# A change to a kernel

A Trainium2 kernel in raw Bass for eight cores. Each change is traced through the code before it is run; then its result is given, and at the end why.

## The inputs

The reference program's inputs, by name, type and shape, before any split over the cores:

~~~text
x: float32 [32, 128, 160]
ctx_2048: float32 [32, 128, 256]
L0_xattn_a1_wq: float32 [160, 1280]
L0_xattn_a1_wk: float32 [160, 1280]
L0_xattn_a1_wv: float32 [160, 1280]
L0_xattn_a1_wo: float32 [1280, 160]
L0_xattn_a1_bo: float32 [160]
L0_xattn_a2_wq: float32 [160, 1280]
L0_xattn_a2_wk: float32 [256, 1280]
L0_xattn_a2_wv: float32 [256, 1280]
L0_xattn_a2_wo: float32 [1280, 160]
L0_xattn_a2_bo: float32 [160]
L0_xattn_ff_w1: float32 [160, 1280]
L0_xattn_ff_b1: float32 [1280]
L0_xattn_ff_w2: float32 [640, 160]
L0_xattn_ff_b2: float32 [160]
L0_xattn_ln1_g: float32 [160]
L0_xattn_ln1_b: float32 [160]
L0_xattn_ln2_g: float32 [160]
L0_xattn_ln2_b: float32 [160]
L0_xattn_ln3_g: float32 [160]
L0_xattn_ln3_b: float32 [160]
L1_xattn_Wq: float32 [160, 160]
L1_xattn_Wk: float32 [160, 256]
L1_xattn_Wv: float32 [160, 256]
L1_xattn_Wk_ip: float32 [160, 256]
L1_xattn_Wv_ip: float32 [160, 256]
L1_xattn_Wo: float32 [160, 160]
L1_xattn_bo: float32 [160]
~~~

## The kernel

This version passes the check below. Parts that the changes do not touch are left out, as marked.

~~~python
from contextlib import ExitStack
import concourse.bass as bass
from concourse import mybir
F32 = mybir.dt.float32
F32R = mybir.dt.float32r
ACT = mybir.ActivationFunctionType
ALU = mybir.AluOpType
AX = mybir.AxisListType
CORES = 8
P = 128
B, N, C = 32 // CORES, 128, 160
T = B * N
CR = C - P
CTX = 256
KC = CTX // P
HEADS, DH = 20, 64
INNER = HEADS * DH
PAIRS = HEADS // 2
FF = 4 * C
FT = FF // P
EPS = 1e-5
SCALE = float(DH) ** -0.5
VCH = 512
VCHUNKS = -(-INNER // VCH)
H1, D1 = 20, 8
TEXT = 77
IP = N - TEXT
SCALE1 = float(D1) ** -0.5
QH = 32 // D1
Q1 = H1 // QH
W1 = B * Q1
SEGS = [(0, TEXT), (TEXT, N)]
GROUP_W = 2
OGROUPS = -(-Q1 // GROUP_W)
LAG_T, LAG_O = 3, 4
STEPS = PAIRS + LAG_O
UNITS = 2 * PAIRS
CTX_AT = 1
K_AHEAD = 2
V_STEP = {(0, 3): 1, (0, 9): 2, (1, 10): 2}
FILL_AT = STEPS - 2
CONSTS = 16 * 3
KV_AT = {PAIRS + 2: 0, PAIRS + 3: 1}
WARM_UP = 18
LAG1_S, LAG1_V = 2, 3
OUTPUT_AT = {6: 0, 8: 1, 11: 2}
ATTENDED_AT = {5: 0, 7: 1, 10: 2}
SUPER = 2
QGROUP = VCH // P
GROUPS = W1 // QGROUP
ROUNDS = W1 // SUPER
QUERY_AT = {3: 2, 4: 3, 5: 4}
K_STACKS = 2
ROW_PAIRS, PAIRED = 2, 2
BLOCK = PAIRED * N
HALF = INNER // 2
SLOTS = 8
# ... lines 58 to 67 left out
CHUNKS = weight_chunks()
EARLY = 12
DVE_EARLY = 4
DVE_LOWS = range(14, 16)
POOL_FIRST = 14
CHUNKS_A_STEP = 2
T_BY_DVE = {(0, 1, 0)} | {(1, p, 0) for p in range(PAIRS)}
POOL_SKIPS = ((0, 0), (0, 6))
SPLIT_LATER = (2, 8)
HT = T // 2
KEYS_AT = {(0, FT - 2): (2,), (0, FT - 1): (3,), (1, 0): (4,)}
PARTS = [(0, 0, B), (1, 0, B), (2, 0, B // 2), (2, B // 2, B)]
def bank_tiles(projection, own):
    tiles = [(projection, 0, 0)] + [("v", 0, 0, j) for j in range(2)]
    for a in range(2):
        for s in range(STEPS):
            if (a, s) in V_STEP:
                tiles += [("v", a, V_STEP[a, s], j) for j in range(2)]
            if s < PAIRS and (a, s) != (0, 0) and (projection == "q" or a == 0 or s >= K_AHEAD):
                tiles.append((projection, a, s))
            if projection == "k" and a == 0 and PAIRS <= s < PAIRS + K_AHEAD:
                tiles.append(("k", 1, s - PAIRS))
        if a == 0:
            tiles += [("v", 1, c, j) for c in range(2) for j in range(2)]
    tiles += [("kv", b) for b in range(0 if projection == "q" else 1, B, 2)]
    tiles += [(own, h, t) for h in range(2) for t in range(FT)]
    return tiles
def places(tiles):
    return {t: i for i, t in enumerate(tiles)}
A_AT, B_AT = places(bank_tiles("q", "gate")), places(bank_tiles("k", "value"))
def v_slot(a, c):
    return (a + c) % 2
def build(nc, x_d, ctx_d, weights_d, rests_d, wo1, wo2, w2, b1_cols, rows, l1_kv, l1_wq, l1_wo, ident_d, mask_d, out_d):
    es = ExitStack()
    with es:
        def sb(name, shape, dt=F32):
            return es.enter_context(nc.sbuf_tensor(name, shape, dt))
        def sem(name):
            return es.enter_context(nc.semaphore(name))
# ... lines 107 to 115 left out
        strB = sb("strB", [P, PAIRS * C])
        kv_w1 = sb("kv_w1", [P, 4 * C])
        rest1 = sb("rest1", [CR, C])
        row = sb("row", [P, 10, C])
        b1c = sb("b1c", [P, 2 * FT])
        ident = sb("ident", [P, P])
        mask = sb("mask", [P, PAIRED + 2 + D1 + 3 * 32])
        top = sb("top", [P, 2, 2, 2 * SUPER * PAIRED])
        minus_half, eps_t = sb("minus_half", [P, B]), sb("eps_t", [P, B])
        warm = sb("warm", [P, 2])
        zero = warm[:, 0:1]
        pair_mask, seg_mask = mask[:, 0:PAIRED], mask[:, PAIRED:PAIRED + 2]
        segments, sum_cols = mask[:, PAIRED + 2:PAIRED + 2 + D1], mask[:, PAIRED + 2 + D1:PAIRED + 2 + D1 + 3 * 32]
        xc = sb("xc", [P, B, C])
        xb = sb("xb", [P, B, C])
        n_hi = sb("n_hi", [P, T], F32R)
        n_lo = sb("n_lo", [P, T], F32R)
        n_rest = sb("n_rest", [P, T], F32R)
        c_all = sb("c_all", [P, 2, KC, T], F32R)
        qT = sb("qT", [P, 2, T])
        kT = sb("kT", [P, 2, T])
        V = sb("V", [P, 2, B, VCH])
# ... lines 138 to 148 left out
        EXT = C + 2 * CR
        n_ext = prob[:, :, :, :].rearrange("p a h n -> p (a h n)")[:, 0:B * EXT].rearrange("p (b c) -> p b c", b=B)
        v_flat = V[:, :, :, :].rearrange("p a b n -> p (a b n)")
# ... lines 152 to 158 left out
        UNIT = Q1 * P
# ... lines 160 to 172 left out
        wo3 = staging[:, wo3_at:wo3_at + OGROUPS * C].rearrange("p (k n) -> p k n", n=C)
# ... lines 174 to 176 left out
        qT1 = c_all[:, :, :, :].rearrange("p s k n -> p (s k) n")
        prob1 = [prob[:, i, :, :].rearrange("p a n -> p (a n)") for i in range(2)]
        wq_main = strB[:, 0:C]
        xT = staging[:, 0:T]
        xTr = staging[0:CR, T:2 * T]
        oT1 = v_flat[:, 0:2 * OGROUPS * N].rearrange("p (b k n) -> p b k n", b=2, k=OGROUPS)
        rden1 = v_flat[:, 2 * OGROUPS * N:3 * OGROUPS * N]
        pA, pB, pY0, pY1 = (es.enter_context(nc.psum_tensor(n, [P, 512], F32)) for n in ("pA", "pB", "pY0", "pY1"))
        pS_, pTO = (es.enter_context(nc.psum_tensor(n, [P, 1024], F32)) for n in ("pS", "pTO"))
        pS0, pS1 = pS_[:, 0:512], pS_[:, 512:1024]
        pT_, pO = pTO[:, 0:512], pTO[:, 512:1024]
        pS = [pS0, pS1]
        pY = [pY0, pY1]
        norm_banks = [(pT_, pO)] * 3 + [(pY0, pY1)]
        x_banks = [pT_, pA]
        q_at = [pS0[:, 0:C], pS1[:, 0:C], pY1[:, 0:C], pY1[:, C:2 * C]]
        qT_at = [pY0 if j < 2 else pB for j in range(GROUPS)]
        y1 = pB[:, 0:C]
        o1, sums1 = pA[:, 0:OGROUPS * N], pY1[:, 0:OGROUPS * N]
        def yout(b):
            return pY[b // 2][:, (b % 2) * C:(b % 2) * C + C]
        ident_in, ln1_in, const_in, ctx_in, wA_in, wB_in, kv1_in, stored = (
            sem(n) for n in ("ident_in", "ln1_in", "const_in", "ctx_in", "wA_in", "wB_in", "kv1_in", "stored"))
        x_in = [sem(f"x_in{i}") for i in range(2)]
        stage_in = [sem(f"stage_in{i}") for i in range(SLOTS)]
# ... lines 202 to 211 left out
            sem(n) for n in ("s_full", "m_done", "e_done", "r_done", "norm_done", "t_full", "t_done", "o_full", "o_done"))
        y_full, x_done, xb_ready = sem("y_full"), sem("x_done"), sem("xb_ready")
        xT_full, xT_done, khi_done, k_split, kT_full, kT1_done, kbd_done, v1_done = (
            sem(n) for n in ("xT_full", "xT_done", "khi_done", "k_split", "kT_full", "kT1_done", "kbd_done", "v1_done"))
        q_full, qhi_done, q_split, qT_full, qT1_done = (
            sem(n) for n in ("q_full", "qhi_done", "q_split", "qT_full", "qT1_done"))
        s1_full, mx1_done, mhi_done, m_split, t1_full, qbd_done, st_full, e1_done, av1_full, r1_done, o1_done, vx_zero, shift_zero = (
            sem(n) for n in ("s1_full", "mx1_done", "mhi_done", "m_split", "t1_full", "qbd_done", "st_full", "e1_done", "av1_full",
                             "r1_done", "o1_done", "vx_zero", "shift_zero"))
        y1_full, x3_done, wo3_in = sem("y1_full"), sem("x3_done"), sem("wo3_in")
        block = es.enter_context(nc.Block())
        def slot(i):
            name, part, c0, c1 = CHUNKS[i]
            k = i % SLOTS
            return staging[0:3 * CR if part == "rest" else P, k * HALF:k * HALF + c1 - c0]
        def hi_part(i):
            name, part, c0, c1 = CHUNKS[i]
            if part == "rest":
                return split[name][2][:, c0:c1]
            return split[name][0][:, c0:c1] if part == "main" else split[name][0][:, part, c0:c1]
        def lo_operands(i):
            name, part, c0, c1 = CHUNKS[i]
            if part == "rest":
                rest = split[name][2][2 * CR:3 * CR, c0:c1]
                return rest, slot(i)[2 * CR:3 * CR, :], rest.bitcast(F32)
            lo = split[name][1][:, c0:c1] if part == "main" else split[name][1][:, part, c0:c1]
            return lo, slot(i), hi_part(i).bitcast(F32)
        @block.sync
        def _(sp_eng):
            def load(i):
                name, part, c0, c1 = CHUNKS[i]
                if i >= SLOTS:
                    sp_eng.wait_ge(lo_done[i % SLOTS], i // SLOTS)
                if part == "rest":
                    source = rests_d[name][:, c0:c1]
                else:
                    k0 = 0 if part == "main" else part * P
                    source = weights_d[name][k0:k0 + P, c0:c1]
                sp_eng.dma_start(slot(i), source).then_inc(stage_in[i % SLOTS], 16)
            for i in range(2):
                sp_eng.dma_start(xc[:, 2 * i:2 * i + 2, :],
                                 x_d[2 * i:2 * i + 2].rearrange("b p c -> p b c")).then_inc(x_in[i], 16)
            sp_eng.dma_start(ident[:, :], ident_d).then_inc(ident_in, 16)
            sp_eng.dma_start(row[:, 0:2, :], rows[0:2].unsqueeze(0).broadcast_to([P, 2, C])).then_inc(ln1_in, 16)
            for i in range(4):
                load(i)
            for i in range(4, EARLY):
                load(i)
            sp_eng.dma_start(ctx_raw, ctx_d.rearrange("b p d -> p b d")).then_inc(ctx_in, 16)
            sp_eng.dma_start(row[:, 2:10, :], rows[2:10].unsqueeze(0).broadcast_to([P, 8, C])).then_inc(const_in, 16)
            sp_eng.dma_start(mask[:, :], mask_d).then_inc(const_in, 16)
            sp_eng.dma_start(b1c[:, :], b1_cols).then_inc(const_in, 16)
            sp_eng.dma_start(wo[0][:, :, :], wo1.rearrange("(t p) n -> p t n", p=P)).then_inc(wA_in, 16)
            sp_eng.dma_start(kv_w1[:, :], l1_kv[1]).then_inc(kv1_in, 16)
            for i in range(EARLY, len(CHUNKS)):
                load(i)
                if CHUNKS[i][0] == "k2" and i + 1 < len(CHUNKS) and CHUNKS[i + 1][0] == "v2":
                    sp_eng.dma_start(wo[1][:, :, :], wo2.rearrange("(t p) n -> p t n", p=P)).then_inc(wB_in, 16)
            sp_eng.wait_ge(y_full, 1)
            sp_eng.dma_start(wo[0][:, 0:FT, :], w2.rearrange("(t p) n -> p t n", p=P)).then_inc(wA_in, 16)
            sp_eng.dma_start(kv_w0, l1_kv[0]).then_inc(wA_in, 16)
            for k in range(SLOTS):
                sp_eng.wait_ge(lo_done[k], len(range(k, len(CHUNKS), SLOTS)))
            sp_eng.dma_start(wo3, l1_wo.rearrange("k p n -> p k n")).then_inc(wo3_in, 16)
            sp_eng.wait_ge(y_full, 2)
            sp_eng.dma_start(wq_main, l1_wq[0:P]).then_inc(wB_in, 16)
            sp_eng.dma_start(rest1[:, :], l1_wq[P:C]).then_inc(wB_in, 16)
            for b in range(B):
                sp_eng.wait_ge(x3_done, b + 1)
                sp_eng.dma_start(out_d[b], xc[:, b, :]).then_inc(stored, 16)
            sp_eng.wait_ge(stored, 16 * B)
        @block.gpsimd
        def _(pool):
# ... lines 285 to 288 left out
            def low(i):
                pool.wait_ge(hi_done[i % SLOTS], i // SLOTS + 1)
                rest = CHUNKS[i][1] == "rest"
                if rest:
                    pool.wait_ge(lo_done[(i - 1) % SLOTS], (i - 1) // SLOTS + 1)
                lo, values, hi = lo_operands(i)
                pool.tensor_tensor(lo, values, hi, ALU.subtract).then_inc(lo_done[i % SLOTS], 1)
                if rest:
                    pool.wait_ge(lo_done[i % SLOTS], i // SLOTS + 1)
            def root(k):
                n, b0, b1 = PARTS[k]
                pool.wait_ge(mv_ready, B * n + b1)
                pool.tensor_tensor(rstd[:, 0, b0:b1], mv[:, b0:b1, 1], eps_t[:, b0:b1], ALU.add).then_inc(var_eps, 1)
                pool.wait_ge(var_eps, k + 1)
                pool.tensor_tensor(rstd[:, 1, b0:b1], rstd[:, 0, b0:b1], minus_half[:, b0:b1], ALU.pow).then_inc(rstd_ready, 1)
            def residual(f):
                if f == 0:
                    pool.wait_ge(const_in, CONSTS)
                    for arrived in x_in:
                        pool.wait_ge(arrived, 16)
                else:
                    pool.wait_ge(x_done, f + 1 if f == 3 else f)
                pool.tensor_tensor(xb[:, :, :], xc[:, :, :],
                                   row[:, 6 + f, :].unsqueeze(1).broadcast_to([P, B, C]), ALU.add).then_inc(xb_ready, 1)
            def normalise(u):
                for hh in range(2):
                    pool.wait_ge(r_done, 2 * u + hh + 1)
                    v = prob[:, u % 2, hh, :].rearrange("p (b n) -> p b n", b=B)
                    pool.tensor_tensor(v, v, rden[:, u % 2, hh, :].unsqueeze(2).broadcast_to([P, B, N]),
                                       ALU.mult).then_inc(norm_done, 1)
            def context_parts(kc):
                if kc == 0:
# ... lines 321 to 379 left out
            def block_keys(w):
                pool.wait_ge(kT1_done, w // QGROUP + 1)
                pool.tensor_tensor(kbd[w].rearrange("p (h n) -> p h n", h=PAIRED),
                                   kT1[:, w * N:(w + 1) * N].bitcast(F32).unsqueeze(1).broadcast_to([P, PAIRED, N]),
                                   pair_mask.unsqueeze(2).broadcast_to([P, PAIRED, N]), ALU.mult).then_inc(kbd_done, 1)
# ... lines 385 to 425 left out
        def _(act):
            def high(i):
                act.wait_ge(stage_in[i % SLOTS], 16 * (i // SLOTS + 1))
                nc.scalar.activation(hi_part(i), slot(i), ACT.Copy).then_inc(hi_done[i % SLOTS], 1)
            def norm_halves(k):
                n, b0, b1 = PARTS[k]
                t = slice(b0 * N, b1 * N)
                act.wait_ge(nT_full, 2 * k + 1)
                nc.scalar.activation(n_hi[:, t], norm_banks[k][0][:, t], ACT.Copy).then_inc(nhi_done, 1)
                act.wait_ge(nT_full, 2 * k + 2)
                nc.scalar.activation(n_rest[0:3 * CR, t], norm_banks[k][1][0:3 * CR, t], ACT.Copy).then_inc(nhi_done, 1)
            def v_copy_a(a, c, j):
                n = min(VCH, INNER - c * VCH)
                act.wait_ge(a_full, A_AT["v", a, c, j] + 1)
                nc.scalar.activation(V[:, v_slot(a, c), 2 * j, 0:n], pA[:, 0:n], ACT.Copy).then_inc(a_done, 1)
            def q_copy(a, p):
                act.wait_ge(a_full, A_AT["q", a, p] + 1)
                if a * PAIRS + p >= 2:
                    act.wait_ge(s_full, 2 * (a * PAIRS + p - 1))
                nc.scalar.activation(qT[:, p % 2, :], pA[:, :], ACT.Copy, scale=SCALE).then_inc(a_done, 1)
# ... lines 446 to 465 left out
            def kv_copy(b):
                if b % 2 == 0:
                    act.wait_ge(a_full, A_AT["kv", b] + 1)
                else:
                    act.wait_ge(b_full, B_AT["kv", b] + 1)
                bank = (pA, pB)[b % 2]
                nc.scalar.activation(kv_raw[b][:, 0:C], bank[:, 0:C], ACT.Copy, scale=SCALE1)
                nc.scalar.activation(kv_raw[b][:, C:2 * C], bank[:, C:2 * C],
                                     ACT.Copy).then_inc((a_done, b_done)[b % 2], 1)
            for i in range(6):
                high(i)
            act.wait_ge(pool_const, 3)
            norm_halves(0)
            for i in range(6, 8):
# ... lines 480 to 487 left out
            for a in range(2):
                if a == 1:
                    for c, j in ((0, 0), (0, 1), (1, 0), (1, 1)):
                        if (c, j) == (1, 1):
                            norm_halves(1)
                        v_copy_a(1, c, j)
                        act.wait_ge(b_full, B_AT["v", 1, c, j] + 1)
                        nc.scalar.activation(V[:, v_slot(1, c), 2 * j + 1, :], pB[:, :], ACT.Copy).then_inc(b_done, 1)
                for s in range(STEPS):
                    if s < PAIRS and (a, s) != (0, 0):
                        q_copy(a, s)
                    if a == 0 and s == CTX_AT:
                        for kc in range(KC):
                            act.wait_ge(cT_full, kc + 1)
                            nc.scalar.activation(c_hi[:, kc, :], pY[kc][:, :], ACT.Copy).then_inc(chi_done, 1)
                    if LAG_T <= s < PAIRS + LAG_T:
                        t_copies(a, s - LAG_T)
# ... lines 505 to 508 left out
            def key_copy(j):
                act.wait_ge(kT_full, j + 1)
                nc.scalar.activation(kT1[:, j * T:(j + 1) * T], pS[j % 2][:, :], ACT.Copy).then_inc(kT1_done, 1)
            nc.scalar.activation(warm[:, 1:2], warm[:, 0:1], ACT.Gelu)
            def gate(h, t):
                k = h * FT + t
                act.wait_ge(a_full, A_AT["gate", h, t] + 1)
                if k == 0:
                    act.wait_ge(const_in, CONSTS)
                if k >= 2:
                    act.wait_ge(b_done, B_AT["value", (k - 2) // FT, (k - 2) % FT] + 1)
                nc.scalar.activation(gl[:, k % 2, 0:HT], pA[:, 0:HT], ACT.Gelu, bias=b1c[:, FT + t:FT + t + 1]).then_inc(a_done, 1)
                for j in KEYS_AT.get((h, t), ()):
                    key_copy(j)
            def input_copies(i):
                act.wait_ge(xT_full, i + 1)
                t = slice(i * HT, (i + 1) * HT)
                nc.scalar.activation(xT[:, t], x_banks[i][:, 0:HT], ACT.Copy)
                nc.scalar.activation(xTr[:, t], x_banks[i][0:CR, HT:T], ACT.Copy).then_inc(xT_done, 1)
            def query_copy(j):
                act.wait_ge(qT_full, j + 1)
                if j >= 4:
                    act.wait_ge(s1_full, 2 * 2 * (j - 3))
                nc.scalar.activation(qT1[:, j % 4, :], qT_at[j][:, :], ACT.Copy).then_inc(qT1_done, 1)
            def query_high(b):
                act.wait_ge(q_full, b + 1)
                if b == 0:
                    act.wait_ge(shift_zero, 1)
                q = q_at[b].rearrange("p (h d) -> p h d", h=H1).unsqueeze(2).broadcast_to([P, H1, 2, D1])
                nc.scalar.activation(q_stack[b][:, :, 0:2, :], q, ACT.Copy).then_inc(qhi_done, 1)
            def block_queries(i):
                act.wait_ge(t1_full, i + 1)
                if i >= 2:
                    act.wait_ge(st_full, 2 * (i - 1))
                for h in range(PAIRED):
                    last = nc.scalar.activation(qbd[i % 2][:, :, h, :], pY0[:, 0:SUPER * N].rearrange("p (w n) -> p w n", w=SUPER),
                                                ACT.Copy, scale=pair_mask[:, h:h + 1])
                last.then_inc(qbd_done, 1)
            def weights1(i):
                act.wait_ge(st_full, 2 * (i + 1))
                if i >= 2:
                    act.wait_ge(av1_full, SUPER * (i - 1))
                nc.scalar.activation(prob1[i % 2], pTO[:, :], ACT.Exp).then_inc(e1_done, 1)
            for b in range(len(KV_AT), B):
                kv_copy(b)
# ... lines 554 to 564 left out
                if t == 1:
                    for b in range(2):
                        query_high(b)
                if t == 2:
                    query_copy(0)
            nc.scalar.activation(warm[:, 1:2], warm[:, 0:1], ACT.Exp)
            for s in range(1, ROUNDS + LAG1_V):
                if s == 1:
                    query_copy(1)
                if s - LAG1_S >= 0 and s - LAG1_S < ROUNDS:
                    weights1(s - LAG1_S)
                if s == 3:
                    for b in range(2, B):
                        query_high(b)
                if s - 1 < ROUNDS:
                    block_queries(s - 1)
                if s == 2:
                    input_copies(1)
                if s in QUERY_AT:
                    query_copy(QUERY_AT[s])
        @block.tensor
        def _(pe):
            def mm(out, l, r, start, stop):
                return nc.tensor.matmul(out, l, r, start=start, stop=stop, skip_group_check=True)
            waited = set()
            def weights_ready(name, cols):
                for i, (n, _, c0, c1) in enumerate(CHUNKS):
                    if n == name and c0 < cols.stop and cols.start < c1 and i not in waited:
                        waited.add(i)
                        pe.wait_ge(lo_done[i % SLOTS], i // SLOTS + 1)
            def terms(name, cols, toks, by_token):
# ... lines 596 to 615 left out
            def into_a(i, name, cols, toks=slice(0, T), by_token=False, n=T, norm=None):
                weights_ready(name, cols)
                if i > 0:
                    pe.wait_ge(a_done, i)
                product(pA[:, 0:n], terms(name, cols, toks, by_token), norm).then_inc(a_full, 1)
            def into_b(i, name, cols, toks=slice(0, T), by_token=False, n=T, norm=None):
                weights_ready(name, cols)
                if i > 0:
                    pe.wait_ge(b_done, i)
                product(pB[:, 0:n], terms(name, cols, toks, by_token), norm).then_inc(b_full, 1)
            def values(into, at, a, c, b):
                n = min(VCH, INNER - c * VCH)
                into(at, f"v{a + 1}", slice(c * VCH, c * VCH + n), slice(b * N, (b + 1) * N), True, n)
            def values_a(a, c, j):
                values(into_a, A_AT["v", a, c, j], a, c, 2 * j)
            def values_b(a, c, j):
                values(into_b, B_AT["v", a, c, j], a, c, 2 * j + 1)
# ... lines 633 to 642 left out
            def keys(a, p, norm=None):
                into_b(B_AT["k", a, p], f"k{a + 1}", slice(p * P, (p + 1) * P), norm=norm)
            def p_transposes(a, p, hh):
                u = a * PAIRS + p
                pe.wait_ge(norm_done, 2 * u + hh + 1)
                if u + hh > 0:
                    pe.wait_ge(t_done, 2 * u + hh)
                for b in range(B):
                    last = nc.tensor.transpose(pT_[:, b * N:(b + 1) * N], prob[:, u % 2, hh, b * N:(b + 1) * N], ident[:, :])
                last.then_inc(t_full, 1)
# ... lines 653 to 782 left out
            def input_transposes(i):
                pe.wait_ge(x_done, 3 + i)
                if i == 1:
                    pe.wait_ge(a_done, len(A_AT))
                for k in range(2):
                    nc.tensor.transpose(x_banks[i][:, k * N:(k + 1) * N], xc[:, 2 * i + k, 0:P], ident[:, :])
                for k in range(2):
                    last = nc.tensor.transpose(x_banks[i][0:CR, (2 + k) * N:(3 + k) * N], xc[:, 2 * i + k, P:C], ident[:, :])
                last.then_inc(xT_full, 1)
            def queries(b):
# ... lines 793 to 798 left out
                mm(q_at[b], xT[:, t], wq_main, b < 3, False)
                mm(q_at[b], xTr[:, t], rest1[:, :], False, b != 2).then_inc(q_full, 1)
            def rows_of(b, g):
                return q_stack[b][:, QH * g:QH * (g + 1), :, :].rearrange("p h s d -> p (h s d)").bitcast(F32)
            def query_transposes(j):
                pe.wait_ge(q_split, (QGROUP * j + QGROUP - 1) // Q1 + 1)
                if j == 2:
                    pe.wait_ge(b_done, len(B_AT))
                elif j > 0:
                    pe.wait_ge(qT1_done, j)
                for k in range(QGROUP):
                    b, g = divmod(QGROUP * j + k, Q1)
                    last = nc.tensor.transpose(qT_at[j][:, k * N:(k + 1) * N], rows_of(b, g), ident[:, :])
                last.then_inc(qT_full, 1)
            def row_pair(r):
                return slice(r * P // ROW_PAIRS, (r + 1) * P // ROW_PAIRS)
            def round_scores(i):
                pe.wait_ge(kbd_done, SUPER * (i + 1))
                pe.wait_ge(qT1_done, (SUPER * i + SUPER - 1) // QGROUP + 1)
                if i == 0:
                    pe.wait_ge(q_split, 2)
                else:
                    pe.wait_ge(mx1_done, 2 * i)
                for w in range(SUPER):
                    j, at = divmod(SUPER * i + w, QGROUP)
                    for r in range(ROW_PAIRS):
# ... lines 825 to 827 left out
                        if w == SUPER - 1:
                            last.then_inc(s1_full, 1)
            def shifted_transposes(i):
                pe.wait_ge(m_split, i + 1)
                if i == 0:
                    pe.wait_ge(qT1_done, 2)
                else:
                    pe.wait_ge(qbd_done, i)
                for w in range(SUPER):
                    b, g = divmod(SUPER * i + w, Q1)
                    last = nc.tensor.transpose(pY0[:, w * N:(w + 1) * N], rows_of(b, g), ident[:, :])
                last.then_inc(t1_full, 1)
            def shifted_scores(i):
                pe.wait_ge(qbd_done, i + 1)
                if i >= 1:
                    pe.wait_ge(e1_done, i)
                for w in range(SUPER):
                    at = (SUPER * i + w) * N
                    for r in range(ROW_PAIRS):
                        rows = row_pair(r)
                        last = mm((pT_, pO)[r][:, w * BLOCK:(w + 1) * BLOCK], kT1[rows, at:at + N],
                                  qbd[i % 2][rows, w, :, :].rearrange("p h n -> p (h n)"), True, True)
                        if w == SUPER - 1:
                            last.then_inc(st_full, 1)
            def window_values(w):
                i, at = divmod(w, SUPER)
                b, g = divmod(w, Q1)
                k, first = divmod(g, GROUP_W)
                pe.wait_ge(e1_done, i + 1)
                pe.wait_ge(v1_done, b + 1)
                if g == 0:
                    if b == 0:
                        pe.wait_ge(xT_done, 2)
                        pe.wait_ge(q_split, B)
                    else:
                        pe.wait_ge(o1_done, b)
                weight = prob1[i % 2].rearrange("p (r w h n) -> p r w h n", r=ROW_PAIRS, w=SUPER, h=PAIRED)
                kind = 2 if g == Q1 - 1 else first
                for h in range(QH):
                    z = (g * QH + h) * 32
                    mm(o1[32 * h:32 * h + 32, k * N:(k + 1) * N], vx[b % 2][:, z:z + 32],
                       weight[:, h // PAIRED, at, h % PAIRED, :], g == 0, first == GROUP_W - 1 or g == Q1 - 1)
                for h in range(QH):
                    last = mm(sums1[32 * h:32 * h + 32, k * N:(k + 1) * N], sum_cols[:, kind * 32:kind * 32 + 32],
                              weight[:, h // PAIRED, at, h % PAIRED, :], g == 0, first == GROUP_W - 1 or g == Q1 - 1)
                last.then_inc(av1_full, 1)
            def output(b):
                if b == 0:
                    pe.wait_ge(wo3_in, 16)
                    pe.wait_ge(qT1_done, GROUPS)
                else:
                    pe.wait_ge(x3_done, b)
                for k in range(OGROUPS):
                    pe.wait_ge(o1_done, b + 1 + (k if b == B - 1 else 0))
                    last = mm(y1, oT1[:, b % 2, k, :], wo3[:, k, :], k == 0, k == OGROUPS - 1)
                last.then_inc(y1_full, 1)
            for b in range(len(KV_AT), B):
                for kc in range(KC):
                    keys_values(b, kc)
            norm_transposes(2)
            key_transposes(0)
# ... lines 889 to 906 left out
            for s in range(1, ROUNDS + LAG1_V):
# ... lines 908 to 911 left out
                if s == 3:
                    for b in range(2, B):
                        queries(b)
                if 0 <= s - LAG1_S < ROUNDS:
                    shifted_scores(s - LAG1_S)
                i = s - LAG1_V
                late = 0 <= i and (SUPER * i + 1) % Q1 == 0
                if 0 <= i:
                    window_values(SUPER * i)
                    if not late:
                        window_values(SUPER * i + 1)
                if s - 1 < ROUNDS:
                    shifted_transposes(s - 1)
                if s == 2:
                    input_transposes(1)
                if s in QUERY_AT:
                    query_transposes(QUERY_AT[s])
                if 0 <= i and late:
                    window_values(SUPER * i + 1)
                if s in OUTPUT_AT:
                    output(OUTPUT_AT[s])
            output(B - 1)
        @block.vector
        def _(dve):
            def low(i):
                dve.wait_ge(hi_done[i % SLOTS], i // SLOTS + 1)
                lo, raw, hi = lo_operands(i)
                nc.vector.tensor_tensor(lo, raw, hi, ALU.subtract).then_inc(lo_done[i % SLOTS], 1)
            def high(i):
                dve.wait_ge(stage_in[i % SLOTS], 16 * (i // SLOTS + 1))
                if CHUNKS[i][0] == "w1" and CHUNKS[i - 1][0] != "w1":
                    dve.wait_ge(a_full, A_AT["q", 0, PAIRS - 1] + 1)
                nc.vector.tensor_copy(hi_part(i), slot(i)).then_inc(hi_done[i % SLOTS], 1)
            def norm_stats(k):
                n, b0, b1 = PARTS[k]
                for b in range(b0, b1):
                    if n == 0 and b % 2 == 0:
                        dve.wait_ge(x_in[b // 2], 16)
                    nc.vector.bn_stats(stat[:, b, :], xc[:, b, :]).then_inc(stats_done, 1)
                for b in range(b0, b1):
                    dve.wait_ge(stats_done, B * n + b + 1)
                    nc.vector.bn_aggr(mv[:, b, :], stat[:, b, :]).then_inc(mv_ready, 1)
            def norm_centre(k):
                n, b0, b1 = PARTS[k]
                for b in range(b0, b1):
                    dve.wait_ge(mv_ready, B * n + b + 1)
                    nc.vector.scalar_tensor_tensor(out=n_ext[:, b, 0:C], in0=xc[:, b, :], scalar=mv[:, b, 0:1],
                                                   in1=row[:, 2 * n, :], op0=ALU.subtract, op1=ALU.mult).then_inc(centred, 1)
            def norm_scale(k):
                n, b0, b1 = PARTS[k]
# ... lines 962 to 970 left out
            def norm_lows(k):
# ... lines 972 to 974 left out
                dve.wait_ge(nhi_done, 2 * k + 1)
                nc.vector.tensor_tensor(n_lo[:, t], main[:, t], n_hi[:, t].bitcast(F32), ALU.subtract).then_inc(nlo_done, 1)
                dve.wait_ge(nhi_done, 2 * k + 2)
                nc.vector.tensor_tensor(n_rest[CR:2 * CR, t], rest[CR:2 * CR, t],
                                        n_rest[CR:2 * CR, t].bitcast(F32), ALU.subtract).then_inc(n_ready, 1)
            def v_copy_b(a, c, j):
                n = min(VCH, INNER - c * VCH)
                dve.wait_ge(b_full, B_AT["v", a, c, j] + 1)
                nc.vector.tensor_copy(V[:, v_slot(a, c), 2 * j + 1, 0:n], pB[:, 0:n]).then_inc(b_done, 1)
            def v_copies(a, c, j):
                n = min(VCH, INNER - c * VCH)
                dve.wait_ge(a_full, A_AT["v", a, c, j] + 1)
                nc.vector.tensor_copy(V[:, v_slot(a, c), 2 * j, 0:n], pA[:, 0:n]).then_inc(a_done, 1)
                v_copy_b(a, c, j)
            def k_copy(a, p):
                dve.wait_ge(b_full, B_AT["k", a, p] + 1)
                if a * PAIRS + p >= 2:
                    dve.wait_ge(s_full, 2 * (a * PAIRS + p - 1))
                nc.vector.tensor_copy(kT[:, p % 2, :], pB[:, :]).then_inc(b_done, 1)
            def maxima(a, p):
                u = a * PAIRS + p
                for hh in range(2):
                    dve.wait_ge(s_full, 2 * u + hh + 1)
                    nc.vector.tensor_reduce(nmx[:, u % 2, hh, :], pS[hh][:, :].rearrange("p (b n) -> p b n", b=B), AX.X,
                                            ALU.max, negate=True).then_inc(m_done, 1)
            def reciprocals(a, p):
                u = a * PAIRS + p
                for hh in range(2):
                    dve.wait_ge(e_done, 2 * u + hh + 1)
                    if u >= 2:
                        dve.wait_ge(norm_done, 2 * (u - 2) + hh + 1)
                    nc.vector.reciprocal(rden[:, u % 2, hh, :], den[:, u % 2, hh, :]).then_inc(r_done, 1)
            def t_copy(a, p, hh):
                u = a * PAIRS + p
                dve.wait_ge(t_full, 2 * u + hh + 1)
                if u >= 1:
                    dve.wait_ge(o_full, u)
                nc.vector.tensor_copy(pT[:, hh, :], pT_[:, :]).then_inc(t_done, 1)
            def o_copy(a, p):
                dve.wait_ge(o_full, a * PAIRS + p + 1)
                nc.vector.tensor_copy(oT[:, :], pO[:, :]).then_inc(o_done, 1)
# ... lines 1016 to 1037 left out
            def split_chunks(s):
                first = EARLY + (s - 1) * CHUNKS_A_STEP
                for i in range(first, min(first + CHUNKS_A_STEP, len(CHUNKS))):
                    high(i)
                    if i in DVE_LOWS:
                        low(i)
# ... lines 1044 to 1083 left out
            def hidden(h, t):
                k = h * FT + t
                dve.wait_ge(b_full, B_AT["value", h, t] + 1)
                dve.wait_ge(a_done, A_AT["gate", h, t] + 1)
                nc.vector.scalar_tensor_tensor(out=hT[:, t, h * HT:(h + 1) * HT], in0=pB[:, 0:HT], scalar=b1c[:, t:t + 1],
                                               in1=gl[:, k % 2, 0:HT], op0=ALU.add, op1=ALU.mult).then_inc(b_done, 1)
            def query_lows(b):
                dve.wait_ge(qhi_done, 2 * (b // 2) + 2 if b >= 2 else b + 1)
                stack = q_stack[b]
                nc.vector.tensor_tensor(stack[:, :, 2, :], q_at[b].rearrange("p (h d) -> p h d", h=H1), stack[:, :, 0, :].bitcast(F32),
                                        ALU.subtract).then_inc(q_split, 1)
            def maxima1(i):
                scores = pS_[:, :].rearrange("p (j n) -> p j n", n=N)
                dve.wait_ge(s1_full, 2 * (i + 1))
                if i >= 2:
                    dve.wait_ge(m_split, i - 1)
                for sg, (s0, s1) in enumerate(SEGS):
                    nc.vector.tensor_reduce(top[:, i % 2, sg, :], scores[:, :, s0:s1], AX.X, ALU.max, negate=True).then_inc(mx1_done, 1)
            def attended(b):
                dve.wait_ge(av1_full, Q1 * (b + 1))
                if b >= 1:
                    dve.wait_ge(o1_done, b)
                nc.vector.reciprocal(rden1, sums1).then_inc(r1_done, 1)
                dve.wait_ge(r1_done, b + 1)
                if b >= 2:
                    dve.wait_ge(y1_full, b - 1)
                if b < B - 1:
                    nc.vector.tensor_tensor(oT1[:, b % 2, :, :].rearrange("p k n -> p (k n)"), o1, rden1, ALU.mult).then_inc(o1_done, 1)
                else:
                    for k in range(OGROUPS):
                        t = slice(k * N, (k + 1) * N)
                        nc.vector.tensor_tensor(oT1[:, b % 2, k, :], o1[:, t], rden1[:, t], ALU.mult).then_inc(o1_done, 1)
            def result(b):
                dve.wait_ge(xb_ready, 4)
                dve.wait_ge(y1_full, b + 1)
                nc.vector.tensor_tensor(xc[:, b, :], y1, xb[:, b, :], ALU.add).then_inc(x3_done, 1)
            for t in range(FT):
                hidden(0, t)
                if t == 0:
                    norm_lows(3)
            add_residual(2, [0])
            for t in range(FT):
# ... lines 1126 to 1132 left out
            for s in range(1, ROUNDS + LAG1_V):
                if s < ROUNDS:
                    maxima1(s)
                if s == 3:
                    for b in range(2, B):
                        query_lows(b)
                if s in ATTENDED_AT:
                    attended(ATTENDED_AT[s])
                if s in OUTPUT_AT:
                    result(OUTPUT_AT[s])
            attended(B - 1)
            result(B - 1)
def kernel(**inputs):
    import numpy as np
    import concourse.bacc as bacc
    from concourse.bass_utils import run_bass_kernel_spmd as run
    def f(name):
        return np.asarray(inputs[name])
    a = {"x": f("x"), "ctx": f("ctx_2048"), "wo1": f("L0_xattn_a1_wo"), "wo2": f("L0_xattn_a2_wo"), "w2": f("L0_xattn_ff_w2"),
         "b1_cols": f("L0_xattn_ff_b1").reshape(2 * FT, P).T}
    split = {"q1": "a1_wq", "k1": "a1_wk", "v1": "a1_wv", "q2": "a2_wq", "k2": "a2_wk", "v2": "a2_wv", "w1": "ff_w1"}
    for name, full in split.items():
        w = f("L0_xattn_" + full)
        a[name] = w
        if w.shape[0] == C:
            a[name + "_rest"] = np.concatenate([w[P:C]] * 3, axis=0)
    rows = ["L0_xattn_ln1_g", "L0_xattn_ln1_b", "L0_xattn_ln2_g", "L0_xattn_ln2_b", "L0_xattn_ln3_g", "L0_xattn_ln3_b",
            "L0_xattn_a1_bo", "L0_xattn_a2_bo", "L0_xattn_ff_b2", "L1_xattn_bo"]
    a["rows"] = np.stack([f(r) for r in rows])
    kv = [np.concatenate([f(f"L1_xattn_Wk{s}").T, f(f"L1_xattn_Wv{s}").T], axis=1).reshape(KC, P, 2 * C) for s in ("", "_ip")]
    a["l1_kv"] = np.concatenate(kv, axis=2)
    a["l1_wq"] = f("L1_xattn_Wq").T
    heads_wo = f("L1_xattn_Wo").T.reshape(Q1, QH, D1, C)
    wo3 = np.zeros((OGROUPS, QH, GROUP_W, 2, D1, C), np.float32)
    for g in range(Q1):
        wo3[g // GROUP_W, :, g % GROUP_W] = heads_wo[g][:, None]
    a["l1_wo"] = wo3.reshape(OGROUPS, P, C)
    pair = np.arange(P)[:, None] // 32 % PAIRED == np.arange(PAIRED)[None, :]
    text = np.arange(P)[:, None] < TEXT
    blank = np.zeros((P, 16), bool)
    both = np.concatenate([text] * D1 + [~text] * D1, axis=1)
    segments = [text, ~text, text, ~text] + [blank[:, 0:1]] * 4
    sums = [both, blank, blank, both, both, both]
    a["mask"] = np.concatenate([pair, text, ~text] + segments + sums, axis=1).astype(np.float32)
    a["ident"] = np.eye(P, dtype=np.float32)
    nc = bacc.Bacc("TRN2", target_bir_lowering=False, num_devices=1)
    arrays, aps = {}, {}
    for name, v in a.items():
        arrays[f"in_{name}"] = v = np.ascontiguousarray(v)
        shape = (B, *v.shape[1:]) if name in ("x", "ctx") else v.shape
        aps[name] = nc.dram_tensor(f"in_{name}", shape, mybir.dt.from_np(v.dtype), kind="ExternalInput").ap()
    out = nc.dram_tensor("out", (B, N, C), F32, kind="ExternalOutput").ap()
    build(nc, aps["x"], aps["ctx"], {n: aps[n] for n in split}, {n: aps[n + "_rest"] for n in split if n + "_rest" in aps},
          aps["wo1"], aps["wo2"], aps["w2"], aps["b1_cols"], aps["rows"], aps["l1_kv"], aps["l1_wq"], aps["l1_wo"],
          aps["ident"], aps["mask"], out)
    per_core = [{n: v[c * B:(c + 1) * B] if n in ("in_x", "in_ctx") else v for n, v in arrays.items()} for c in range(CORES)]
    r = run(nc, per_core, core_ids=list(range(CORES)))
    return np.concatenate([r.results[c]["out"] for c in range(CORES)], axis=0)
~~~

## The check

Each version is built for the chip and then run in the instruction-level simulator with its race detector on. The run must end, and the outputs must be finite and agree with the reference within bounds. A version can fail by a data race, a semaphore race, a deadlock, NaN or inf, wrong values, a read of memory that it has not written, or a refusal by the build. The simulator fills memory that was never written with NaN and refuses most reads of bytes that still belong to an earlier tile.

## Change 1, to the kernel above

~~~diff
--- before.py
+++ after.py
@@ -39,12 +39,12 @@
 K_AHEAD = 2
 V_STEP = {(0, 3): 1, (0, 9): 2, (1, 10): 2}
 FILL_AT = STEPS - 2
-CONSTS = 16 * 3
+CONSTS = 16 * 4
 KV_AT = {PAIRS + 2: 0, PAIRS + 3: 1}
 WARM_UP = 18
 LAG1_S, LAG1_V = 2, 3
-OUTPUT_AT = {6: 0, 8: 1, 11: 2}
-ATTENDED_AT = {5: 0, 7: 1, 10: 2}
+OUTPUT_AT = {7: 0, 9: 1, 12: 2}
+SUMS_AT = {5: 0, 7: 1, 10: 2}
 SUPER = 2
 QGROUP = VCH // P
 GROUPS = W1 // QGROUP
@@ -97,7 +97,7 @@
 A_AT, B_AT = places(bank_tiles("q", "gate")), places(bank_tiles("k", "value"))
 def v_slot(a, c):
     return (a + c) % 2
-def build(nc, x_d, ctx_d, weights_d, rests_d, wo1, wo2, w2, b1_cols, rows, l1_kv, l1_wq, l1_wo, ident_d, mask_d, out_d):
+def build(nc, x_d, ctx_d, weights_d, rests_d, wo1, wo2, w2, b1_cols, rows, l1_kv, l1_wq, l1_wo, ident_d, mask_d, spread_d, out_d):
     es = ExitStack()
     with es:
         def sb(name, shape, dt=F32):
@@ -119,13 +119,14 @@
         row = sb("row", [P, 10, C])
         b1c = sb("b1c", [P, 2 * FT])
         ident = sb("ident", [P, P])
-        mask = sb("mask", [P, PAIRED + 2 + D1 + 3 * 32])
+        mask = sb("mask", [P, PAIRED + 2 + D1 + Q1 * 32])
         top = sb("top", [P, 2, 2, 2 * SUPER * PAIRED])
+        spread = sb("spread", [P, OGROUPS, P])
         minus_half, eps_t = sb("minus_half", [P, B]), sb("eps_t", [P, B])
         warm = sb("warm", [P, 2])
         zero = warm[:, 0:1]
         pair_mask, seg_mask = mask[:, 0:PAIRED], mask[:, PAIRED:PAIRED + 2]
-        segments, sum_cols = mask[:, PAIRED + 2:PAIRED + 2 + D1], mask[:, PAIRED + 2 + D1:PAIRED + 2 + D1 + 3 * 32]
+        segments, sum_cols = mask[:, PAIRED + 2:PAIRED + 2 + D1], mask[:, PAIRED + 2 + D1:PAIRED + 2 + D1 + Q1 * 32]
         xc = sb("xc", [P, B, C])
         xb = sb("xb", [P, B, C])
         n_hi = sb("n_hi", [P, T], F32R)
@@ -180,7 +181,8 @@
         xT = staging[:, 0:T]
         xTr = staging[0:CR, T:2 * T]
         oT1 = v_flat[:, 0:2 * OGROUPS * N].rearrange("p (b k n) -> p b k n", b=2, k=OGROUPS)
-        rden1 = v_flat[:, 2 * OGROUPS * N:3 * OGROUPS * N]
+        rden1 = v_flat[:, 2 * OGROUPS * N:2 * OGROUPS * N + N]
+        o_raw = v_flat[:, 2 * OGROUPS * N + N:2 * OGROUPS * N + N + OGROUPS * N]
         pA, pB, pY0, pY1 = (es.enter_context(nc.psum_tensor(n, [P, 512], F32)) for n in ("pA", "pB", "pY0", "pY1"))
         pS_, pTO = (es.enter_context(nc.psum_tensor(n, [P, 1024], F32)) for n in ("pS", "pTO"))
         pS0, pS1 = pS_[:, 0:512], pS_[:, 512:1024]
@@ -191,8 +193,8 @@
         x_banks = [pT_, pA]
         q_at = [pS0[:, 0:C], pS1[:, 0:C], pY1[:, 0:C], pY1[:, C:2 * C]]
         qT_at = [pY0 if j < 2 else pB for j in range(GROUPS)]
-        y1 = pB[:, 0:C]
-        o1, sums1 = pA[:, 0:OGROUPS * N], pY1[:, 0:OGROUPS * N]
+        y1 = [(pB if b < B - 1 else pY0)[:, 0:C] for b in range(B)]
+        o1, sums1, r1 = pA[:, 0:OGROUPS * N], pY1[:, 0:N], pB[:, 0:OGROUPS * N]
         def yout(b):
             return pY[b // 2][:, (b % 2) * C:(b % 2) * C + C]
         ident_in, ln1_in, const_in, ctx_in, wA_in, wB_in, kv1_in, stored = (
@@ -215,9 +217,9 @@
             sem(n) for n in ("xT_full", "xT_done", "khi_done", "k_split", "kT_full", "kT1_done", "kbd_done", "v1_done"))
         q_full, qhi_done, q_split, qT_full, qT1_done = (
             sem(n) for n in ("q_full", "qhi_done", "q_split", "qT_full", "qT1_done"))
-        s1_full, mx1_done, mhi_done, m_split, t1_full, qbd_done, st_full, e1_done, av1_full, r1_done, o1_done, vx_zero, shift_zero = (
+        s1_full, mx1_done, mhi_done, m_split, t1_full, qbd_done, st_full, e1_done, av1_full, r1_done, r1_full, o_copied, o1_done, vx_zero, shift_zero = (
             sem(n) for n in ("s1_full", "mx1_done", "mhi_done", "m_split", "t1_full", "qbd_done", "st_full", "e1_done", "av1_full",
-                             "r1_done", "o1_done", "vx_zero", "shift_zero"))
+                             "r1_done", "r1_full", "o_copied", "o1_done", "vx_zero", "shift_zero"))
         y1_full, x3_done, wo3_in = sem("y1_full"), sem("x3_done"), sem("wo3_in")
         block = es.enter_context(nc.Block())
         def slot(i):
@@ -260,6 +262,7 @@
             sp_eng.dma_start(ctx_raw, ctx_d.rearrange("b p d -> p b d")).then_inc(ctx_in, 16)
             sp_eng.dma_start(row[:, 2:10, :], rows[2:10].unsqueeze(0).broadcast_to([P, 8, C])).then_inc(const_in, 16)
             sp_eng.dma_start(mask[:, :], mask_d).then_inc(const_in, 16)
+            sp_eng.dma_start(spread[:, :, :], spread_d).then_inc(const_in, 16)
             sp_eng.dma_start(b1c[:, :], b1_cols).then_inc(const_in, 16)
             sp_eng.dma_start(wo[0][:, :, :], wo1.rearrange("(t p) n -> p t n", p=P)).then_inc(wA_in, 16)
             sp_eng.dma_start(kv_w1[:, :], l1_kv[1]).then_inc(kv1_in, 16)
@@ -534,6 +537,8 @@
                 act.wait_ge(q_full, b + 1)
                 if b == 0:
                     act.wait_ge(shift_zero, 1)
+                if b == 2:
+                    act.wait_ge(q_full, B)
                 q = q_at[b].rearrange("p (h d) -> p h d", h=H1).unsqueeze(2).broadcast_to([P, H1, 2, D1])
                 nc.scalar.activation(q_stack[b][:, :, 0:2, :], q, ACT.Copy).then_inc(qhi_done, 1)
             def block_queries(i):
@@ -568,11 +573,18 @@
                 if t == 2:
                     query_copy(0)
             nc.scalar.activation(warm[:, 1:2], warm[:, 0:1], ACT.Exp)
+            def output_copy(b):
+                act.wait_ge(av1_full, Q1 * (b + 1))
+                if b >= 1:
+                    act.wait_ge(o1_done, b)
+                nc.scalar.activation(o_raw, o1, ACT.Copy).then_inc(o_copied, 1)
             for s in range(1, ROUNDS + LAG1_V):
                 if s == 1:
                     query_copy(1)
                 if s - LAG1_S >= 0 and s - LAG1_S < ROUNDS:
                     weights1(s - LAG1_S)
+                if s in SUMS_AT:
+                    output_copy(SUMS_AT[s])
                 if s == 3:
                     for b in range(2, B):
                         query_high(b)
@@ -582,6 +594,7 @@
                     input_copies(1)
                 if s in QUERY_AT:
                     query_copy(QUERY_AT[s])
+            output_copy(B - 1)
         @block.tensor
         def _(pe):
             def mm(out, l, r, start, stop):
@@ -860,26 +873,34 @@
                         pe.wait_ge(xT_done, 2)
                         pe.wait_ge(q_split, B)
                     else:
-                        pe.wait_ge(o1_done, b)
+                        pe.wait_ge(o_copied, b)
+                        pe.wait_ge(r1_done, b)
                 weight = prob1[i % 2].rearrange("p (r w h n) -> p r w h n", r=ROW_PAIRS, w=SUPER, h=PAIRED)
-                kind = 2 if g == Q1 - 1 else first
                 for h in range(QH):
                     z = (g * QH + h) * 32
                     mm(o1[32 * h:32 * h + 32, k * N:(k + 1) * N], vx[b % 2][:, z:z + 32],
                        weight[:, h // PAIRED, at, h % PAIRED, :], g == 0, first == GROUP_W - 1 or g == Q1 - 1)
                 for h in range(QH):
-                    last = mm(sums1[32 * h:32 * h + 32, k * N:(k + 1) * N], sum_cols[:, kind * 32:kind * 32 + 32],
-                              weight[:, h // PAIRED, at, h % PAIRED, :], g == 0, first == GROUP_W - 1 or g == Q1 - 1)
+                    last = mm(sums1[32 * h:32 * h + 32, :], sum_cols[:, g * 32:g * 32 + 32],
+                              weight[:, h // PAIRED, at, h % PAIRED, :], g == 0, g == Q1 - 1)
                 last.then_inc(av1_full, 1)
-            def output(b):
+            def spread_sums(b):
+                pe.wait_ge(r1_done, b + 1)
                 if b == 0:
-                    pe.wait_ge(wo3_in, 16)
                     pe.wait_ge(qT1_done, GROUPS)
                 else:
                     pe.wait_ge(x3_done, b)
                 for k in range(OGROUPS):
+                    last = mm(r1[:, k * N:(k + 1) * N], spread[:, k, :], rden1, True, True)
+                last.then_inc(r1_full, 1)
+            def starts_item(w):
+                return w % Q1 == 0
+            def output(b):
+                if b == 0:
+                    pe.wait_ge(wo3_in, 16)
+                for k in range(OGROUPS):
                     pe.wait_ge(o1_done, b + 1 + (k if b == B - 1 else 0))
-                    last = mm(y1, oT1[:, b % 2, k, :], wo3[:, k, :], k == 0, k == OGROUPS - 1)
+                    last = mm(y1[b], oT1[:, b % 2, k, :], wo3[:, k, :], k == 0, k == OGROUPS - 1)
                 last.then_inc(y1_full, 1)
             for b in range(len(KV_AT), B):
                 for kc in range(KC):
@@ -915,21 +936,23 @@
                 if 0 <= s - LAG1_S < ROUNDS:
                     shifted_scores(s - LAG1_S)
                 i = s - LAG1_V
-                late = 0 <= i and (SUPER * i + 1) % Q1 == 0
+                if i >= 1 and starts_item(SUPER * i - 1):
+                    window_values(SUPER * i - 1)
                 if 0 <= i:
                     window_values(SUPER * i)
-                    if not late:
+                    if not starts_item(SUPER * i + 1):
                         window_values(SUPER * i + 1)
+                if s in OUTPUT_AT:
+                    output(OUTPUT_AT[s])
                 if s - 1 < ROUNDS:
                     shifted_transposes(s - 1)
                 if s == 2:
                     input_transposes(1)
                 if s in QUERY_AT:
                     query_transposes(QUERY_AT[s])
-                if 0 <= i and late:
-                    window_values(SUPER * i + 1)
-                if s in OUTPUT_AT:
-                    output(OUTPUT_AT[s])
+                if s - 1 in SUMS_AT:
+                    spread_sums(SUMS_AT[s - 1])
+            spread_sums(B - 1)
             output(B - 1)
         @block.vector
         def _(dve):
@@ -1099,24 +1122,27 @@
                     dve.wait_ge(m_split, i - 1)
                 for sg, (s0, s1) in enumerate(SEGS):
                     nc.vector.tensor_reduce(top[:, i % 2, sg, :], scores[:, :, s0:s1], AX.X, ALU.max, negate=True).then_inc(mx1_done, 1)
-            def attended(b):
+            def sums_inverted(b):
                 dve.wait_ge(av1_full, Q1 * (b + 1))
                 if b >= 1:
-                    dve.wait_ge(o1_done, b)
+                    dve.wait_ge(r1_full, b)
                 nc.vector.reciprocal(rden1, sums1).then_inc(r1_done, 1)
-                dve.wait_ge(r1_done, b + 1)
+            def attended(b):
+                dve.wait_ge(o_copied, b + 1)
                 if b >= 2:
                     dve.wait_ge(y1_full, b - 1)
+                dve.wait_ge(r1_full, b + 1)
                 if b < B - 1:
-                    nc.vector.tensor_tensor(oT1[:, b % 2, :, :].rearrange("p k n -> p (k n)"), o1, rden1, ALU.mult).then_inc(o1_done, 1)
+                    nc.vector.tensor_tensor(oT1[:, b % 2, :, :].rearrange("p k n -> p (k n)"), o_raw, r1,
+                                            ALU.mult).then_inc(o1_done, 1)
                 else:
                     for k in range(OGROUPS):
                         t = slice(k * N, (k + 1) * N)
-                        nc.vector.tensor_tensor(oT1[:, b % 2, k, :], o1[:, t], rden1[:, t], ALU.mult).then_inc(o1_done, 1)
+                        nc.vector.tensor_tensor(oT1[:, b % 2, k, :], o_raw[:, t], r1[:, t], ALU.mult).then_inc(o1_done, 1)
             def result(b):
                 dve.wait_ge(xb_ready, 4)
                 dve.wait_ge(y1_full, b + 1)
-                nc.vector.tensor_tensor(xc[:, b, :], y1, xb[:, b, :], ALU.add).then_inc(x3_done, 1)
+                nc.vector.tensor_tensor(xc[:, b, :], y1[b], xb[:, b, :], ALU.add).then_inc(x3_done, 1)
             for t in range(FT):
                 hidden(0, t)
                 if t == 0:
@@ -1136,10 +1162,13 @@
                 if s == 3:
                     for b in range(2, B):
                         query_lows(b)
-                if s in ATTENDED_AT:
-                    attended(ATTENDED_AT[s])
+                if s in SUMS_AT:
+                    sums_inverted(SUMS_AT[s])
+                if s - 1 in SUMS_AT:
+                    attended(SUMS_AT[s - 1])
                 if s in OUTPUT_AT:
                     result(OUTPUT_AT[s])
+            sums_inverted(B - 1)
             attended(B - 1)
             result(B - 1)
 def kernel(**inputs):
@@ -1169,11 +1198,17 @@
     a["l1_wo"] = wo3.reshape(OGROUPS, P, C)
     pair = np.arange(P)[:, None] // 32 % PAIRED == np.arange(PAIRED)[None, :]
     text = np.arange(P)[:, None] < TEXT
-    blank = np.zeros((P, 16), bool)
-    both = np.concatenate([text] * D1 + [~text] * D1, axis=1)
-    segments = [text, ~text, text, ~text] + [blank[:, 0:1]] * 4
-    sums = [both, blank, blank, both, both, both]
-    a["mask"] = np.concatenate([pair, text, ~text] + segments + sums, axis=1).astype(np.float32)
+    segments = [text, ~text, text, ~text] + [text & ~text] * 4
+    sums = np.zeros((P, Q1, 32), bool)
+    sums[:, 0, 2 * Q1:] = True
+    spread = np.zeros((QH, 32, OGROUPS, QH, GROUP_W, 2, D1), np.float32)
+    for g in range(Q1):
+        for sg in range(2):
+            sums[:, g, 2 * g + sg] = (text if sg == 0 else ~text)[:, 0]
+            for h in range(QH):
+                spread[h, 2 * g + sg, g // GROUP_W, h, g % GROUP_W, sg] = 1.0
+    a["mask"] = np.concatenate([pair, text, ~text] + segments + [sums.reshape(P, Q1 * 32)], axis=1).astype(np.float32)
+    a["spread"] = spread.reshape(P, OGROUPS, P)
     a["ident"] = np.eye(P, dtype=np.float32)
     nc = bacc.Bacc("TRN2", target_bir_lowering=False, num_devices=1)
     arrays, aps = {}, {}
@@ -1184,7 +1219,7 @@
     out = nc.dram_tensor("out", (B, N, C), F32, kind="ExternalOutput").ap()
     build(nc, aps["x"], aps["ctx"], {n: aps[n] for n in split}, {n: aps[n + "_rest"] for n in split if n + "_rest" in aps},
           aps["wo1"], aps["wo2"], aps["w2"], aps["b1_cols"], aps["rows"], aps["l1_kv"], aps["l1_wq"], aps["l1_wo"],
-          aps["ident"], aps["mask"], out)
+          aps["ident"], aps["mask"], aps["spread"], out)
     per_core = [{n: v[c * B:(c + 1) * B] if n in ("in_x", "in_ctx") else v for n, v in arrays.items()} for c in range(CORES)]
     r = run(nc, per_core, core_ids=list(range(CORES)))
     return np.concatenate([r.results[c]["out"] for c in range(CORES)], axis=0)
~~~

### Trace

1. The hunks in order.
 - Constants: `CONSTS` 48 to 64; `OUTPUT_AT` {7:0, 9:1, 12:2}; `ATTENDED_AT` becomes `SUMS_AT` {5:0, 7:1, 10:2}.
 - `build` gains `spread_d`. `mask` grows to 2+2+8+160 = 172 columns; new SBUF `spread` [128, 3, 128].
 - `rden1` shrinks to 128 columns at `v_flat` 768..896; new `o_raw` at 896..1280.
 - `y1` becomes a list (`pB` for b<3, `pY0` for b=3); `sums1` = `pY1[:, 0:128]`; new `r1` = `pB[:, 0:384]`.
 - New semaphores `r1_full`, `o_copied`. One more DMA on `const_in`.
 - ACT: `query_high(2)` waits `q_full` 4; new `output_copy`.
 - PE: window waits, sums matmuls, `spread_sums`, `output`, deferral of an item's first window, order in the s loop.
 - DVE: `attended` split into `sums_inverted` and `attended`; `result` reads `y1[b]`.
 - Host: new `sums`, `spread`, argument plumbing.

2. Constants. Q1 = 5, QH = 4, OGROUPS = 3, ROUNDS = 10, and s runs 1..12. `const_in` now receives row, mask, spread and b1c, 4 × 16 = 64 = `CONSTS`. The wait is for the full total, so no partial count is trusted.

3. Does PE read `spread` before its bytes land? PE has no printed wait on `const_in`. ACT `gate` at k == 0 waits 64 before the increment of `a_done`, and the later `into_a` calls and `pe.wait_ge(a_done, len(A_AT))` follow that. The load precedes PE's read; `sum_cols` is covered likewise.

4. Host layout. The mask concatenation has 2+1+1+8+160 = 172 columns, matching. `sums[:, g, 2g+sg]` puts window g, segment sg on row 32h+2g+sg. Could the reciprocal meet zero? Rows 10..31 are given ones at g = 0, so they hold a positive total. Rows 2..9 receive zeros at g = 0 and their segment's sum later; `sums_inverted` waits for all five windows. No row stays zero.

5. `spread[h, 2g+sg, g//2, h, g%2, sg]` = 1 over all D1. As lhsT [128, 128] for group k, output row 32h+16(g%2)+8sg+d receives rden1 row 32h+2g+sg. That is the row order of `wo3` and of `o1`. For k = 2 the g%2 = 1 rows have no source, so r1 is 0 there; `wo3` is also zero there, and the product is finite because `o1` is.

6. PSUM bits. The sums matmul has start only at g == 0, on quadrant h of `pY1`, and accumulates g = 1..4 in the same columns. Each quadrant is its own zero region per the Trainium skill's PSUM page, so h = 1 does not clear h = 0. `r1` uses start=True three times in one bank: this clears bits, not data, and nothing accumulates there. Fine.

7. Operand legality. `attended` takes `o_raw` (SBUF) and `r1` (PSUM): one PSUM tensor input. Shapes are [128, 384] each, or [128, 128] per k for b = 3. `output_copy` is ACT PSUM to SBUF, fp32. The spread matmul has fp32 operands, 128 columns, inside one bank.

8. Window order on PE. i = s−3. s=5: w4, with w5 skipped since 5 % 5 == 0. s=6: i = 3, `starts_item(5)` so w5, then 6, 7. s=7: 8, 9. s=8: `starts_item(9)` false; 10, 11. s=10: 14, 15 skipped. s=11: 15, 16, 17. s=12: 18, 19. Every window runs once, in order, so `av1_full` counts hold. Items finish at s = 5, 7, 10, 12, matching `SUMS_AT` and the tail calls.

9. Is w5's `prob1[0]` overwritten while deferred? `weights1(4)` at s=6 waits `av1_full` 6, which includes w5. `weights1(9)` waits 16, which includes w15. Does that close a cycle? w5 needs `e1_done` 3, `o_copied` 1 and `r1_done` 1, all from s=5 on ACT and DVE. Before it on PE, `shifted_scores(4)` needs `e1_done` 4 and `qbd_done` 5, both from ACT s=5. For w15: `shifted_scores(9)` needs `e1_done` 9 (ACT s=10), then `o_copied` 3 (s=10). No cycle.

10. Item 0. ACT s=5: `weights1(3)` waits `av1_full` 4; `output_copy(0)` waits 5, met by w4 in PE's s=5; `block_queries(4)` then waits `t1_full` 5, issued by PE after w4. DVE s=5: reciprocal, `r1_done` 1. PE s=6 ends with `spread_sums(0)`, waiting `r1_done` 1 and `qT1_done` 5 (`query_copy(4)`, ACT s=5), so `pB` is free of query transposes. DVE s=6: `maxima1(6)`, then `attended(0)` on `r1_full` 1. PE s=7: `output(0)` waits `o1_done` 1; DVE s=7 `result(0)` comes after `sums_inverted(1)`, which needs w9, issued before `output(0)`. It proceeds.

11. Item 1: `spread_sums(1)` at s=8 waits `r1_done` 2 and `x3_done` 1 (DVE s=7); `output(1)` s=9. Item 2: `spread_sums(2)` s=11 waits `x3_done` 2 (DVE s=9); `output(2)` s=12. Tail: `sums_inverted(3)` waits `av1_full` 20 and `r1_full` 3; `spread_sums(3)` waits `x3_done` 3 from DVE s=12; `output_copy(3)` waits `o1_done` 3; `attended(3)` raises `o1_done` to 4, 5, 6 and `output(3)` waits 4, 5, 6. It ends.

12. Reuse. `o_raw`: next write waits `o1_done` b. `rden1`: next write waits `r1_full` b. `o1` and `sums1`: next item's first window waits `o_copied` b and `r1_done` b. `oT1[b%2]`: `attended` waits `y1_full` b−1. `r1` rewritten only after `x3_done` b, which follows DVE's `attended(b-1)` and `result(b-1)`.

13. Bank collisions. For b<3 `output(b)` writes `pB` after the single `o1_done`, so DVE has finished reading `r1`. For b = 3 PE writes between DVE's slice reads, but in `pY0` while DVE reads `pB`. Is `pY0` still read by ACT `block_queries(9)`? PE's `shifted_scores(9)` waited `qbd_done` 10. ACT reads `pA` while DVE reads `pY1`, different banks.

14. `query_high(2)` waiting `q_full` 4: `q_at[2]` and `q_at[3]` share `pY1`, and the added wait keeps ACT off it while PE writes item 3. Printed PE s=3 issues both queries before `shifted_scores(1)`. ACT's earlier `weights1(1)` needs only that later `st_full`, and block-query transposes come from s=2. The opening of `queries` is left out.

15. `o_raw` reaches column 1280, where the old `rden1` ended at 1152. `v_flat` has 4096 columns, so it is in bounds; the aliases on lines 152 to 176 are partly left out, so 1152..1280 cannot be confirmed free. SBUF grows 256 + 1536 = 1792 bytes a partition; the total cannot be formed.

16. Hidden Pool waits. `o1_done` 1 now needs PE's s=6 `spread_sums(0)`, behind `shifted_transposes(5)`, which waits `m_split` 6. A hidden Pool wait on `o1_done` ahead of that split would stall; the vx code is left out, and no printed line has such a wait.

17. Forecast: no printed line fails. The riskiest new access is the last item's `output(3)` beside DVE's sliced reads of `r1`, closed by `(pB if b < B - 1 else pY0)` together with the `qbd_done` wait. Remaining doubt sits in the unseen `v_flat` aliases, the space total and Pool's waits. A pass is expected.

Verdict before the run: it passes the check (chance of passing: 84 in 100).

### Result

The version passed the check. It also gave the right result on a Trainium2 chip.

## Why change 1 passed

A near version failed with a data race:

~~~text
PsumBankConflict: PSUM bank conflict (core 0): PE WRITE(pB) and the earlier DVE READ(pB) both use PSUM bank 1, partitions 0-31, and nothing orders them: the earlier instruction is DVE instruction #288 and engine PE is only synchronized with DVE instructions through #286.
Prior Instruction I-3710 : DVE TensorTensor out=[dt.float32@V_set+640:[[4096, 128], [1, 128]]] in=[dt.float32@V_set+1152:[[4096, 128], [1, 128]], dt.float32@pB_set+256:[[512, 128], [1, 128]]] op=AluOpType.mult  update:S[o1_done]++1
[cut]
~~~

From that version to this one:

~~~diff
--- before.py
+++ after.py
@@ -194,5 +194,5 @@
         q_at = [pS0[:, 0:C], pS1[:, 0:C], pY1[:, 0:C], pY1[:, C:2 * C]]
         qT_at = [pY0 if j < 2 else pB for j in range(GROUPS)]
-        y1 = pB[:, 0:C]
+        y1 = [(pB if b < B - 1 else pY0)[:, 0:C] for b in range(B)]
         o1, sums1, r1 = pA[:, 0:OGROUPS * N], pY1[:, 0:N], pB[:, 0:OGROUPS * N]
         def yout(b):
@@ -901,5 +901,5 @@
                 for k in range(OGROUPS):
                     pe.wait_ge(o1_done, b + 1 + (k if b == B - 1 else 0))
-                    last = mm(y1, oT1[:, b % 2, k, :], wo3[:, k, :], k == 0, k == OGROUPS - 1)
+                    last = mm(y1[b], oT1[:, b % 2, k, :], wo3[:, k, :], k == 0, k == OGROUPS - 1)
                 last.then_inc(y1_full, 1)
             for b in range(len(KV_AT), B):
@@ -1143,5 +1143,5 @@
                 dve.wait_ge(xb_ready, 4)
                 dve.wait_ge(y1_full, b + 1)
-                nc.vector.tensor_tensor(xc[:, b, :], y1, xb[:, b, :], ALU.add).then_inc(x3_done, 1)
+                nc.vector.tensor_tensor(xc[:, b, :], y1[b], xb[:, b, :], ALU.add).then_inc(x3_done, 1)
             for t in range(FT):
                 hidden(0, t)
~~~

The easiest place to break is the last item. `attended(3)` multiplies in three slices, each reading `r1` in `pB` and raising `o1_done`. `output(3)` starts after the first slice because of `pe.wait_ge(o1_done, b + 1 + (k if b == B - 1 else 0))`. PE therefore writes its result while DVE may still read `pB`.

The near version wrote that result to `pB`. Its message names DVE #288: output at V+640 = 384 + 256 and input at `pB`+256, which is the k = 2 slice. PE is synchronized only through #286, so #286 is likely the k = 0 slice and the PE write likely the first matmul of `output(3)`. The columns differ, but the PSUM page's rule, like the message, goes by bank and 32-partition quadrant.

This version has `(pB if b < B - 1 else pY0)`, used by both `output` and `result`. `pY0` is free by then: its last reader, `block_queries(9)`, raises `qbd_done` to 10, and `shifted_scores(9)` waited for 10 earlier on PE. Items 0 to 2 may keep `pB`, because one unsliced multiply raises `o1_done` after all of `r1` is read. The next `spread_sums` waits `x3_done`.

The trace in hindsight. The forecast was right. Step 13 decided it: it sets PE's writes against DVE's slice reads and closes them with the separate bank and the `qbd_done` wait, the very pair that the near version's message reports. One detail of step 9 is false: it takes all three counts that it names for w5 from s=5, but `e1_done` 3 is raised by `weights1(2)`, which ACT runs at s=4. That is earlier, so the step's finding of no cycle stands. Step 16 asked about a Pool wait in left-out code and step 15 about aliases and space; both rested on lines not printed. In the simulator the pass settles them: the build found space, no hidden Pool wait stalled the run, and no conflict on V columns 1152 to 1280 was reported. Step 14 also left the opening of `queries` unseen. The chip run gave the right result, which is separate evidence.

To carry over. When a consumer on PE is released slice by slice while DVE still reads later slices from PSUM, check that PE's output lies in another bank than those reads, and that this bank's earlier readers have been waited for.
